# A change to a kernel

A Trainium2 kernel in raw Bass. Each change is traced through the code before it is run; then its result is given, and at the end why.

## The inputs

The reference program's inputs, by name, type and shape:

~~~text
L0_attn_x: float32 [32, 256, 128]
L0_attn_qkv_w: float32 [128, 384]
L0_attn_qkv_b: float32 [384]
L0_attn_rq_w: float32 [128, 32]
L0_attn_rq_b: float32 [32]
L0_attn_rkv_w: float32 [128, 64]
L0_attn_rkv_b: float32 [64]
L0_attn_rout_w: float32 [32, 128]
L0_attn_rout_b: float32 [128]
L0_attn_out_w: float32 [128, 128]
L0_attn_out_b: float32 [128]
L0_attn_gl_w: float32 [8, 1]
L0_attn_gr_w: float32 [8, 1]
L0_ffn_weight: float32 [128, 128]
L0_ffn_ln_gamma: float32 [128]
L0_ffn_ln_beta: float32 [128]
L1_attn_W_qkv: float32 [128, 384]
L1_attn_b_qkv: float32 [384]
L1_attn_W_out: float32 [128, 128]
L1_attn_b_out: float32 [128]
L1_attn_w_sur: float32 [128]
L1_attn_b_sur: float32 []
L1_attn_threshold: float32 []
L1_ffn_w1_w: float32 [512, 128]
L1_ffn_w1_s: float32 [512]
L1_ffn_w2_w: float32 [512, 128]
L1_ffn_w2_s: float32 [512]
L1_ffn_h1_w: float32 [512, 512]
L1_ffn_h1_s: float32 [512]
L1_ffn_h2_w: float32 [512, 512]
L1_ffn_h2_s: float32 [512]
L1_ffn_w3_w: float32 [128, 512]
L1_ffn_w3_s: float32 [128]
~~~

## The kernel

This version passes the check below. Parts that the changes do not touch are left out, as marked.

~~~python
from contextlib import ExitStack
import numpy as np
import concourse.bass as bass
from concourse import mybir
F32 = mybir.dt.float32
BF16 = mybir.dt.bfloat16
I32 = mybir.dt.int32
ALU = mybir.AluOpType
ACT = mybir.ActivationFunctionType
AX_X = mybir.AxisListType.X
P = 128
NB, T, D = 32, 256, 128
BLK = T // P
H, HD = 16, 8
HP = H // 2
NLAT, LH, LD = 64, 4, 32
POOL = T // NLAT
HID = 512
HC = HID // P
BANK = 512
# ... lines 21 to 23 left out
BIG = 1e30
SCALE = float(1.0 / np.sqrt(HD))
LN_EPS, FFN_LN_EPS, FFN_EPS, QB = 1e-5, 1e-3, 1e-5, 128.0
MIN_COSH = float(np.float32(1.0 + 1e-7))
PRE = 8
PRE_CHUNKS = NB * T // (P * PRE)
SCOLS = H * T + H * P
UNIT = 2 * BANK
UNITS = SCOLS // UNIT
def shape_constants():
    bf = np.dtype("bfloat16")
    q, k = np.arange(P)[:, None], np.arange(P)[None, :]
    c = {}
    c["ident"] = np.eye(P, dtype=np.float32)
    c["ident_bf"] = np.eye(P, dtype=bf)
    own = (k < q)
    first = own | ((q == 0) & (k == 0))
    prev = (k >= q) & (k >= 1)
    neg = lambda ok: np.where(ok, 0.0, -BIG)
# ... lines 43 to 49 stand in the diff
        chunk = (b * P + q) // POOL
        blocks.append(np.tile(neg((lat < chunk) | ((chunk == 0) & (lat == 0))), (1, LH)))
    c["winl"] = np.concatenate(blocks, 1).astype(bf)
    ok = (np.arange(P)[:, None] % NLAT) < np.arange(T)[None, :] // POOL
    c["winl_t"] = neg(ok).astype(bf)
    sel = np.zeros((P, H + LH // 2, P), np.float32)
    for h in range(H):
        sel[h, h, :] = 1
        sel[MLO + h, h, :] = 1
    for p in range(LH // 2):
        for e in range(2):
            sel[H + 2 * p + e, H + p, e * NLAT:(e + 1) * NLAT] = 1
            sel[MLO + H + 2 * p + e, H + p, e * NLAT:(e + 1) * NLAT] = 1
    c["sel"] = sel.astype(bf)
    rows = np.arange(P)[:, None, None] // NLAT
    heads = 2 * np.arange(LH // 2)[None, :, None] + rows
    c["lat_cols"] = (heads == (np.arange(LD) // (LD // LH))[None, None, :]).astype(np.float32)
    ones = np.zeros((P, LH // 2, 2 * LD), np.float32)
    ones[:, :, LD:LD + LH] = heads == np.arange(LH)[None, None, :]
    c["lat_ones"] = ones
    c["lat_rows"] = (np.arange(LD)[:, None] // (LD // LH) == np.arange(LH)[None, :]).astype(np.float32)
# ... lines 71 to 77 left out
    def __init__(self, sem, per=1, step=1, start=0):
        self.sem, self.per, self.step, self.start = sem, per, step, start
    def at(self, s, n=None):
        n = self.per if n is None else n
        each = self.per * self.step
        return s.t * each + (n * self.step + self.start - s.lag * each)
# ... lines 84 to 97 left out
        self.first, self.middle, self.last, self.end, self.out = (Sequence(t, LAG[n]) if n in phase.stages else None for n in LAG)
# ... lines 99 to 102 left out
class Buffer:
    def __init__(self, ap, uses, full, free):
        self.ap, self.uses, self.full, self.free = ap, uses, full, free
    def use(self, run, name):
        before = 0
# ... lines 108 to 113 left out
def nth(n, units):
    return sum((k in units) == (n in units) for k in range(n + 1))
class Use:
    def __init__(self, buffer, count):
        self.ap, self.full, self.free, self.count = buffer.ap, buffer.full, buffer.free, count
    def wait_free(self, pe):
        pe.wait_ge(self.free, self.count + 1)
    def wait_full(self, eng):
        eng.wait_ge(self.full, self.count + 1)
# ... lines 123 to 127 left out
def build(nc, A, out):
    ctx = ExitStack()
    with ctx:
        def sb(name, shape, dt=F32):
            return ctx.enter_context(nc.sbuf_tensor(name, list(shape), dt))
        def sem(name):
            return ctx.enter_context(nc.semaphore(name))
        ahead = []
        def sig(name, per=1, step=1, start=0):
            s = Signal(sem(name), per, step, start)
            if start:
                ahead.append(s)
# ... lines 140 to 146 stand in the diff
        w_qkv0, b_qk0, b_v0 = sb("w_qkv0", [P, 3 * D]), sb("b_qk0", [P, 2]), sb("b_v0", [P, D])
        w_rq, b_rq = sb("w_rq", [P, LD]), sb("b_rq", [LD, 1])
        w_rkv, b_rk, b_rv = sb("w_rkv", [P, 2 * LD]), sb("b_rk", [LD, 1]), sb("b_rv", [P, LD])
        w_rout, b_rout = sb("w_rout", [LD, D]), sb("b_rout", [P, D])
        w_out0, b_out0 = sb("w_out0", [P, D]), sb("b_out0", [P, D])
        gate_l, gate_r = sb("gate_l", [P, HD]), sb("gate_r", [P, HD])
        w_qs = sb("w_qs", [P, D])
        gam_col, bet_col = sb("gam_col", [P, 1]), sb("bet_col", [P, 1])
        w_qkv1, b_qk1, b_v1 = sb("w_qkv1", [P, 3 * D]), sb("b_qk1", [P, 2 * D]), sb("b_v1", [P, D])
# ... lines 156 to 158 left out
        h1t, h2t = sb("h1t", [P, HC, HID]), sb("h2t", [P, HC, HID])
# ... lines 160 to 170 left out
        def borrow(chunk_shape):
            nonlocal borrowed
            size = PRE_CHUNKS * int(np.prod(chunk_shape))
# ... lines 174 to 229 left out
        gated = zc[:, (UNITS - 1) * UNIT:UNITS * UNIT].rearrange("p (c t) -> p c t", c=HC)
        prob1 = zs
        y1 = local
        hid1, hid2, hid3 = (sb(n, [P, HC, T]) for n in ("hid1", "hid2", "hid3"))
        xatt, xold = sb("xatt", [P, BLK, D]), sb("xold", [P, BLK, D])
        scr = nc.dram_tensor("scr", [2, 2, P, len(SLOTS), T], BF16, kind="Internal").ap()
        pu = ctx.enter_context(nc.psum_tensor("pu", [P, 2, UNIT], F32))
        pav = ctx.enter_context(nc.psum_tensor("pav", [P, 2 * BANK], F32))
        pm = ctx.enter_context(nc.psum_tensor("pm", [P, 2, BANK], F32))
        F, M, L, E, O = "first", "middle", "last", "end", "out"
        MAX, MIN, EXP, COSH, SUB = ([f"{n}{u}" for u in range(UNITS)] for n in ("max", "min", "exp", "cosh", "sub"))
        uses = lambda stage, names: [(stage, n) for n in names]
        PAIRS = [use for u in range(UNITS) for use in ((M, EXP[u]), (L, COSH[u]))]
        UNIT_USES = [uses(M, MAX[0::2]) + uses(L, MIN[0::2]) + PAIRS[0::3] + uses(L, SUB[0::3]),
# ... lines 244 to 250 stand in the diff
        def buffer(name, ap, users):
            one = Buffer(ap, users, sem(name + "_full"), sig(name + "_free", start=1).sem)
            return {n: one for _, n in users}
        score_banks = buffer("unit0", pu[:, 0, :], UNIT_USES[0]) | buffer("unit1", pu[:, 1, :], UNIT_USES[1]) | buffer("av", pav[:, :], AV_USES)
        misc_banks = buffer("misc0", pm[:, 0, :], MISC_USES[0]) | buffer("misc1", pm[:, 1, :], MISC_USES[1])
        unit = avuse = lambda run, n: score_banks[n].use(run, n)
        misc = lambda run, n: misc_banks[n].use(run, n)
        loads = []
        consts_in, passed = sem("consts_in"), sem("passed")
# ... lines 260 to 277 left out
        masked0 = sig("masked0", UNITS + 1)
# ... lines 279 to 286 left out
        sqrt_done, ln_done, exp1_done, masked1 = (sig(n, UNITS) for n in ("sqrt_done", "ln_done", "exp1_done", "masked1"))
        SQUARED_BY_POOL, SUMMED_BY_POOL, SQUARED_LOG_BY_POOL = (1, 4), (4, 5), (2, 3, 5)
        sum_done = [sig("sum_done_dve", UNITS - len(SUMMED_BY_POOL)), sig("sum_done_pool", len(SUMMED_BY_POOL))]
        squared = [sig("squared_act", UNITS - len(SQUARED_BY_POOL)), sig("squared_pool", len(SQUARED_BY_POOL))]
        hid2_ready, hid3_ready, xold_ready = sig("hid2_ready"), sig("hid3_ready"), sig("xold_ready")
        sq_done = [sig("sq_done_act", UNITS - len(SQUARED_LOG_BY_POOL)), sig("sq_done_pool", len(SQUARED_LOG_BY_POOL))]
        sil_ready, hid1_ready = sig("sil_ready"), sig("hid1_ready")
        out_done = sig("out_done", 1, 16, start=1)
        dve_link = {F: sig("dve_first", DVE_LINKS[F]), M: sig("dve_middle", DVE_LINKS[M]), L: sig("dve_last", DVE_LINKS[L]), E: sig("dve_end", DVE_LINKS[E])}
        act_link = {M: sig("act_middle", 2), L: sig("act_last", 1)}
        pool_link = {F: sig("pool_first", 5)}
# ... lines 298 to 308 left out
        def links_of(eng, counters, run):
            seqs = {F: run.first, M: run.middle, L: run.last, E: run.end, O: run.out}
# ... lines 311 to 315 left out
                if phase.trips == 1:
                    iteration(Run(phase, phase.t0))
                else:
                    with eng.Fori(phase.t0, phase.t0 + phase.trips) as t:
                        iteration(Run(phase, t))
        block = ctx.enter_context(nc.Block())
        def row(ap, n=P):
            return ap.rearrange("(o n) -> o n", o=1).to_broadcast([n, ap.shape[0]])
# ... lines 324 to 330 stand in the diff
            (w_qkv0[:], A["L0_attn_qkv_w"]), (b_qk0[:], A["b_qk0_cols"]),
            (b_v0[:], row(A["L0_attn_qkv_b"][2 * D:3 * D])), (w_rq[:], A["L0_attn_rq_w"]), (b_rq[:], col(A["L0_attn_rq_b"])),
            (w_rkv[:], A["L0_attn_rkv_w"]), (b_rk[:], col(A["L0_attn_rkv_b"][0:LD])), (b_rv[:], row(A["L0_attn_rkv_b"][LD:2 * LD])),
            (w_rout[:], A["L0_attn_rout_w"]), (b_rout[:], row(A["L0_attn_rout_b"])), (w_out0[:], A["L0_attn_out_w"]),
            (b_out0[:], row(A["L0_attn_out_b"])), (gate_l[:], row(A["L0_attn_gl_w"].rearrange("a o -> (a o)"))),
            (gate_r[:], row(A["L0_attn_gr_w"].rearrange("a o -> (a o)"))), (w_tern, A["L0_ffn_weight"]),
            (gam_row, row(A["L0_ffn_ln_gamma"])), (bet_row, row(A["L0_ffn_ln_beta"])),
            (gam_col[:], col(A["L0_ffn_ln_gamma"])), (bet_col[:], col(A["L0_ffn_ln_beta"])),
# ... lines 339 to 341 left out
            (w1t[:], A["w1t"]), (w2t[:], A["w2t"]), (h1t[:], A["h1t"].rearrange("(c p) n -> p c n", p=P)),
# ... lines 343 to 351 left out
        def _(sp):
# ... lines 353 to 362 left out
            def stack(layer, s, run):
                sp.wait_ge(stacked[layer].sem, stacked[layer].at(s, 0))
                apart(sp)
                sp.wait_ge(parts_ready[layer].sem, parts_ready[layer].at(s))
                apart(sp)
                for side, cols in enumerate((slice(0, T), slice(T, 2 * T))):
                    for part in range(3):
                        slots = [n for n, pair in enumerate(SLOTS) if pair[side] == part]
                        step = slots[1] - slots[0]
                        sp.dma_start(scr[layer, side, :, slots[0]:slots[-1] + 1:step, :],
                                     bc(parts[:, part:part + 1, cols], [P, len(slots), T])).then_inc(scr_written[layer].sem, 16)
                sp.wait_ge(scr_written[layer].sem, scr_written[layer].at(s))
                apart(sp)
                if layer == 0 and run.middle is not None:
                    unit(run, f"exp{UNITS - 1}").wait_full(sp)
                    apart(sp)
                if layer == 1 and run.last is not None:
                    unit(run, f"cosh{UNITS - 1}").wait_full(sp)
                    apart(sp)
                half = P // 2
                for e in range(2):
                    sp.dma_start(q_st[layer][e * half:(e + 1) * half, :, e, :],
                                 scr[layer, 0].rearrange("(p e d) s t -> e (d s) p t", e=2, d=HD)[e]).then_inc(stacked[layer].sem, 16)
                sp.dma_start(k_st[layer][:], scr[layer, 1].rearrange("(p r) s t -> (r s) p t", p=HP)).then_inc(stacked[layer].sem, 16)
            def load_x(i):
                sp.dma_start(x[:], x_seq[bass.ds(i, 1)].rearrange("o p k d -> p (o k) d")).then_inc(x_in.sem, 16)
            def iteration(run):
# ... lines 390 to 392 left out
                if o:
                    misc(run, "yffn").wait_drained(sp)
# ... lines 395 to 409 left out
        def _(dve):
# ... lines 411 to 466 left out
            lim = float(np.float32(QB - FFN_EPS)) / QB
# ... lines 468 to 480 left out
            def moments(dst_st, dst_mv, dst_ve, src, eps, ready, link):
                for k in range(BLK):
                    last = V.bn_stats(dst_st[:, k, :], src[:, k, :])
# ... lines 484 to 488 left out
            def normed(dst, src, mvs, rstd, ready, s):
                dve.wait_ge(ready.sem, ready.at(s))
                for k in range(BLK):
                    last = V.tensor_scalar(dst[:, k, :], src[:, k, :], mvs[:, k, 0:1], rstd[:, k:k + 1], ALU.subtract, ALU.mult)
                return last
            def split1(m, link):
                dve.wait_ge(hi_ready[1].sem, hi_ready[1].at(m))
                link(V.tensor_tensor(resid[:], qk_t[:], parts[:, 0, :], ALU.subtract))
                link(V.tensor_copy(parts[:, 1, :], resid[:]))
                V.tensor_tensor(parts[:, 2, :], resid[:], parts[:, 1, :], ALU.subtract).then_inc(parts_ready[1].sem, 1)
            def head_norm(layer, use, dst, link, extra=None):
# ... lines 500 to 519 left out
            def latent_projections(run, f):
                u = misc(run, "rqkv")
# ... lines 522 to 527 left out
                V.tensor_tensor(rk_m[:], bc(rk_t[:].unsqueeze(1), [LD, LH, NLAT]), bc(lat_rows[:].unsqueeze(2), [LD, LH, NLAT]), ALU.mult).then_inc(rk_ready.sem, 1)
                V.tensor_tensor(rv_st[:, :, 0:LD], bc(rv[:].unsqueeze(1), [P, LH // 2, LD]), lat_cols[:], ALU.mult).then_inc(rv_ready.sem, 1)
# ... lines 530 to 554 left out
            def remote_bias(run):
                u = misc(run, "rem")
# ... lines 557 to 570 left out
            def layer0_out(run, m):
                u = misc(run, "y0")
# ... lines 573 to 577 left out
            def importance(l, link):
                dve.wait_ge(xs1_ready.sem, xs1_ready.at(l))
                link(V.tensor_reduce(out=imp[:], in_=xs1, axis=AX_X, op=ALU.add))
                V.tensor_scalar(imp[:], imp[:], b_sur[:], None, ALU.add).then_inc(imp_ready.sem, 1)
# ... lines 582 to 595 left out
            def sinh_series(m, link):
# ... lines 597 to 599 left out
                coefficients = [1.0 / np.prod(np.arange(2, 2 * k + 2, dtype=np.float64)) for k in (5, 4, 3, 2, 1)]
# ... lines 601 to 604 left out
            def embedding(m, link):
                dve.wait_ge(exps_ready.sem, exps_ready.at(m))
                V.tensor_tensor(ctime[:], epos[:], eneg[:], ALU.add)
                link(V.tensor_tensor(sfac[:], epos[:], eneg[:], ALU.subtract))
                link(V.scalar_tensor_tensor(sfac[:], sfac[:], 0.5, rnom[:], ALU.mult, ALU.mult), apart)
                link(V.copy_predicated(sfac[:], small[:].bitcast(I32), poly[:]))
                link(V.tensor_tensor(sfac[:], sfac[:], ksign[:], ALU.mult))
                e3 = emb[:].rearrange("p k (h d) -> p (k h) d", d=HD)
                link(V.tensor_tensor(e3, u_qk[:].rearrange("p k (h d) -> p (k h) d", d=HD), bc(sfac[:].unsqueeze(2), [P, NV, HD]), ALU.mult))
                V.tensor_scalar(e3[:, :, 0:1], ctime[:].unsqueeze(2), 0.5, None, ALU.mult).then_inc(emb_ready.sem, 1)
# ... lines 615 to 619 left out
            def clamp_minima(run):
                unit(run, f"min{UNITS - 1}").wait_drained(dve)
                V.tensor_scalar(zmin[:], zmin[:], MIN_COSH, None, ALU.max).then_inc(zmin_ready.sem, 1)
            def clamp_cosh(run, n):
                u = unit(run, f"cosh{n}")
                u.wait_full(dve)
                if n == UNITS - 1:
# ... lines 627 to 631 left out
            def sum_cosh(l, n):
                c = slice(n * UNIT, (n + 1) * UNIT)
                dve.wait_ge(sqrt_done.sem, sqrt_done.at(l, n + 1))
                V.tensor_tensor(zc[:, c], zc[:, c], zs[:, c], ALU.add).then_inc(sum_done[0].sem, 1)
            def least_squares(l, link):
                dve.wait_ge(zln_ready.sem, zln_ready.at(l))
                z3 = zd[:].rearrange("p (k h) -> p k h", k=BLK)
                link(V.scalar_tensor_tensor(nmax[1][:], z3, -1.0, z3, ALU.mult, ALU.mult))
                link(V.tensor_copy(nmax2[1][:, :, 0:H], nmax[1][:]))
                V.tensor_tensor(nmax2[1][:, :, MLO:MLO + H], nmax[1][:], nmax2[1][:, :, 0:H], ALU.subtract).then_inc(nmax_ready[1].sem, 1)
            def shift(run, l, n):
# ... lines 643 to 645 left out
                u = unit(run, f"sub{n}")
# ... lines 647 to 661 left out
            def output(run, o):
                u = misc(run, "yffn")
                dve.wait_ge(xold_ready.sem, xold_ready.at(o))
                u.wait_full(dve)
                V.tensor_tensor(xold[:], u.ap[:, 0:T].rearrange("p (k d) -> p k d", k=BLK), xold[:], ALU.add).then_inc(u.free, 1)
            def iteration(run):
# ... lines 668 to 671 left out
                for n in range(UNITS):
                    if m:
                        heads_reduced(unit(run, f"max{n}"), n, nblocks, ALU.max, True)
                    if f and n == 1:
                        dve.wait_ge(x_in.sem, x_in.at(f))
                        moments(st, mv, ve, x, LN_EPS, var0, link[F])
                if m:
                    latent_maxima(run, m, link[M])
                for n in range(UNITS):
                    if l:
                        heads_reduced(unit(run, f"min{n}"), n, zblocks, ALU.min, False)
                    if e and n == 1:
                        head_norm(1, avuse(run, "avT1"), y1, link[E], spike)
# ... lines 685 to 688 left out
                if f:
                    pool_tokens(run, f, link[F])
                for n in range(UNITS):
                    if l:
                        clamp_cosh(run, n)
                    if m and n == 2:
                        latent_out(run)
                    if m and n == 4:
                        latent_norm(run, link[M])
                if m:
                    remote_bias(run)
                if f:
# ... lines 701 to 722 stand in the diff
                    moments(st1, mv1, ve1, x1, LN_EPS, var1, link[M])
                if l:
                    shift(run, l, 0)
                if m:
                    normed(xn1, x1, mv1, rs1, rstd1, m).then_inc(xn1_ready.sem, 1)
                if l:
                    shift(run, l, 1)
                if e:
                    hidden3(run, 1)
                if m:
# ... lines 733 to 748 stand in the diff
        @block.gpsimd
        def _(pool):
            G = nc.gpsimd
            RMAX, RADD = bass.bass_isa.ReduceOp.max, bass.bass_isa.ReduceOp.add
            pool.wait_ge(zeros_set, 2)
            pool.sem_inc(pre_scale, 2)
            STEPS = 6
            with pool.Fori(0, PRE_CHUNKS // 2) as c:
                for k in range(2):
# ... lines 758 to 782 left out
            def power(dst, src, var, done, s):
                pool.wait_ge(var.sem, var.at(s))
                G.tensor_tensor(dst[:], src[:], mhalf[:, 0:BLK], ALU.pow).then_inc(done.sem, 1)
# ... lines 786 to 804 left out
            def hidden1(l):
                pool.wait_ge(sil_ready.sem, sil_ready.at(l))
                G.tensor_tensor(hid1[:], hid1[:], gated, ALU.mult).then_inc(hid1_ready.sem, 1)
# ... lines 808 to 813 left out
            def clip_input(run, f):
                if run.middle:
                    misc(run, "y0").wait_drained(pool)
# ... lines 817 to 822 left out
            def window(run, n):
                unit(run, f"exp{n}").wait_drained(pool)
# ... lines 825 to 836 left out
            def window_edge(m):
                pool.wait_ge(masked0.sem, masked0.at(m, UNITS))
# ... lines 839 to 842 left out
            def gate_remote(run):
                misc(run, "rem").wait_drained(pool)
                G.tensor_tensor(d4(gr), d4(remote), bc(gate_r[:].unsqueeze(1), [P, BLK * H, HD]), ALU.mult).then_inc(gr_ready.sem, 1)
            def sum_cosh(l, n):
                c = slice(n * UNIT, (n + 1) * UNIT)
                pool.wait_ge(sqrt_done.sem, sqrt_done.at(l, n + 1))
                G.tensor_tensor(zc[:, c], zc[:, c], zs[:, c], ALU.add).then_inc(sum_done[1].sem, 1)
# ... lines 850 to 853 left out
            def square_cosh(run, l, n):
                c = slice(n * UNIT, (n + 1) * UNIT)
                unit(run, f"cosh{n}").wait_drained(pool)
                G.tensor_tensor(zs[:, c], zc[:, c], zc[:, c], ALU.mult).then_inc(squared[1].sem, 1)
# ... lines 858 to 864 left out
            def iteration(run):
# ... lines 866 to 871 left out
                if f:
                    power(rs, ve, var0, rstd0, f)
                    normed(f)
                    power_again(f, link[F])
                    normed_again(f)
                if l:
                    if e:
                        avuse(run, "av1").wait_full(pool)
                    apart(pool)
                    G.tensor_copy(v_st[1][:, :, :, 0:HD], v_new[:].rearrange("p k (h d) -> p k h d", d=HD)).then_inc(v1_ready.sem, 1)
                if l:
                    hidden1(l)
                if f:
                    split0(f, link[F])
# ... lines 886 to 896 stand in the diff
                    G.tensor_tensor(x1res[:], x1[:], bc(b_out1[:].unsqueeze(1), [P, BLK, D]), ALU.add).then_inc(x1res_ready.sem, 1)
                if l:
                    for n in SUMMED_BY_POOL:
                        sum_cosh(l, n)
                if m:
                    power(rs1, ve1, var1, rstd1, m)
                if l:
                    square(l, 2)
# ... lines 905 to 924 left out
        def _(act):
            S = nc.scalar
            for dst, src in loads:
                act.dma_start(dst, src).then_inc(consts_in, 16)
# ... lines 929 to 949 left out
            def hi_part(layer, other, s):
                if other:
                    act.wait_ge(scr_written[1 - layer].sem, scr_written[1 - layer].at(other))
                S.activation(parts[:, 0, :], qk_t[:], ACT.Copy).then_inc(hi_ready[layer].sem, 1)
# ... lines 954 to 962 left out
            def copied(u, dst, src):
                u.wait_full(act)
                S.activation(dst, src, ACT.Copy).then_inc(u.free, 1)
# ... lines 966 to 969 left out
            def weights0(run, n):
                u = unit(run, f"exp{n}")
# ... lines 972 to 979 left out
            def norm_exps(m, link):
                act.wait_ge(mink_ready.sem, mink_ready.at(m))
                link(S.activation(lnw[:], mink[:], ACT.Ln))
                S.activation(rnom[:], lnw[:], ACT.Exp, scale=-0.5)
                link(S.activation(nom[:], lnw[:], ACT.Exp, scale=0.5))
                S.activation(epos[:], nom[:], ACT.Exp)
                S.activation(eneg[:], nom[:], ACT.Exp, scale=-1.0).then_inc(exps_ready.sem, 1)
            def operands1(run, m):
                u = misc(run, "embT")
                u.wait_full(act)
                if run.first:
                    act.wait_ge(parts_ready[0].sem, parts_ready[0].at(run.first))
                S.activation(qk_t[:], u.ap, ACT.Copy).then_inc(u.free, 1)
                u.wait_drained(act)
                hi_part(1, run.first, m)
            def silu(run, l, c):
# ... lines 996 to 998 left out
                S.activation(hid1[:, c, :], u.ap[:, 0:T], ACT.Silu, scale=s1[:, c:c + 1]).then_inc(u.free, 1)
# ... lines 1000 to 1009 left out
            def gelu(layer, done):
                flat = layer[:].rearrange("p c t -> p (c t)")
                S.activation(flat, flat, ACT.Gelu).then_inc(done.sem, 1)
            def square_cosh(run, n):
                c = slice(n * UNIT, (n + 1) * UNIT)
                unit(run, f"cosh{n}").wait_drained(act)
                S.activation(zs[:, c], zc[:, c], ACT.Square).then_inc(squared[0].sem, 1)
# ... lines 1017 to 1020 left out
            def root(l, n):
                c = slice(n * UNIT, (n + 1) * UNIT)
                done = squared[n in SQUARED_BY_POOL]
                act.wait_ge(done.sem, done.at(l, nth(n, SQUARED_BY_POOL)))
                S.activation(zs[:, c], zs[:, c], ACT.Sqrt, bias=minus1[:]).then_inc(sqrt_done.sem, 1)
# ... lines 1026 to 1037 left out
            def weights1(run, n):
                c = slice(n * UNIT, (n + 1) * UNIT)
                unit(run, f"sub{n}").wait_drained(act)
                S.activation(prob1[:, c], zc[:, c], ACT.Exp, scale=-SCALE).then_inc(exp1_done.sem, 1)
            def iteration(run):
                f, m, l, e, o = run.first, run.middle, run.last, run.end, run.out
                link = links_of(act, act_link, run)
                if o:
                    misc(run.before(), "f3_0").wait_drained(act)
                    misc(run.before(), "f3_1").wait_drained(act)
                    gelu(hid3, hid3_ready)
# ... lines 1049 to 1071 left out
                if m:
                    latent_weights(run)
                for n in range(UNITS + 1):
                    if m and n < UNITS:
                        weights0(run, n)
                    if m and n == UNITS:
                        u = misc(run, "latT")
                        copied(u, lat_t[:], u.ap[0:LD, 0:T])
                    if l and n and n - 1 not in SQUARED_BY_POOL:
# ... lines 1081 to 1093 stand in the diff
                    importance_exp(l)
                if m:
                    gate_exp(m)
                if e:
                    hidden(run, "f3", 0, hid3, g2)
                if l:
                    u = misc(run, "mT1")
                    copied(u, m_t[1][:], u.ap.bitcast(BF16)[:, 0:T])
                if m:
                    u = misc(run, "mixT")
# ... lines 1104 to 1106 left out
                        log(l, n)
                        square_log(l, n)
                    log(l, 2)
                if m:
                    u = misc(run, "x1T")
                    copied(u, xn1_t[:], u.ap[:, 0:T])
                if l:
                    log(l, 3)
                    weights1(run, 0)
# ... lines 1116 to 1131 stand in the diff
                for one in link.values():
                    one.end()
            phases(act, iteration)
        @block.tensor
        def _(pe):
            PE = nc.tensor
            pe.wait_ge(weights_ready, 1)
            def scores_by_query(u, layer, n, masks):
                u.wait_free(pe)
                per = 4 if n < 2 else 2
                width = BANK // per
                q = slice(0, P) if n < 2 else slice(P, T)
                for b in range(2):
                    bank = u.ap[:, b * BANK:(b + 1) * BANK]
                    for s in range(per):
# ... lines 1147 to 1154 stand in the diff
            def scores_by_key(u, layer, n, scores, shifts):
                u.wait_free(pe)
                for b in range(2):
                    if n < 4:
                        pairs, keys, queries, width = [2 * n + b], slice(0, P), slice(0, T), 2 * T
                    else:
                        pairs, keys, queries, width = [4 * (n - 4) + 2 * b, 4 * (n - 4) + 2 * b + 1], slice(P, T), slice(P, T), 2 * P
                    products = []
                    for s, hp in enumerate(pairs):
                        o, w = b * BANK + s * width, width // 2
                        if scores:
                            products.append((u.ap[:, o:o + width], k_st[layer][:, hp, keys], q_st[layer][:, hp, :, queries]))
                        if shifts:
                            products += [(u.ap[:, o + e * w:o + (e + 1) * w], sel[:, 2 * hp + e, :], m_t[layer][:, queries]) for e in range(2)]
                    for k, (dst, a, b_) in enumerate(products):
                        last = PE.matmul(dst, a, b_, start=(k == 0), stop=(k == len(products) - 1))
                last.then_inc(u.full, 1)
            def attend(use, layer, prob, groups=range(4)):
                if 0 in groups:
                    use.wait_free(pe)
                for v in groups:
                    for g in range(4):
                        h = 4 * v + g
                        PE.matmul(use.ap[32 * g:32 * g + 32, v * T:(v + 1) * T], v_st[layer][:, 0, h, :], prob[:, h * T:(h + 1) * T], start=True, stop=False)
                    for g in range(4):
                        h = 4 * v + g
                        last = PE.matmul(use.ap[32 * g:32 * g + 32, v * T + P:(v + 1) * T], v_st[layer][:, 1, h, :],
                                         prob[:, H * T + h * P:H * T + (h + 1) * P], start=False, stop=True)
                if 3 in groups:
                    last.then_inc(use.full, 1)
            def attended_t(use_t, layer):
                use_t.wait_free(pe)
                for k in range(BLK):
                    for v in range(4):
                        last = PE.transpose(use_t.ap[:, k * BANK + v * P:k * BANK + (v + 1) * P], o_t[:, v, k * P:(k + 1) * P], ident[:])
                last.then_inc(use_t.full, 1)
            def transposed(u, srcs):
                u.wait_free(pe)
                for n, src in enumerate(srcs):
                    last = PE.transpose(u.ap[:, n * P:(n + 1) * P], src, ident[:])
                last.then_inc(u.full, 1)
            def maxima_t(u, layer, s):
                pe.wait_ge(nmax_ready[layer].sem, nmax_ready[layer].at(s))
                u.wait_free(pe)
                for k in range(BLK):
                    last = PE.transpose(u.ap.bitcast(BF16)[:, k * P:(k + 1) * P], nmax2[layer][:, k, :], ident_bf[:])
                last.then_inc(u.full, 1)
            def project0(run):
# ... lines 1203 to 1205 left out
                PE.matmul(u.ap[:, 0:T], w_qkv0[:, 0:D], xn_t[:], start=True, stop=True)
                PE.matmul(u.ap[:, T:2 * T], w_qkv0[:, D:2 * D], xn_t[:], start=True, stop=True).then_inc(u.full, 1)
            def project_latent(run, f):
                u = misc(run, "rqkv")
                u.wait_free(pe)
                pe.wait_ge(pooled_ready.sem, pooled_ready.at(f))
                PE.matmul(u.ap[0:LD, 0:T], w_rq[:], xn_t[:], start=True, stop=True)
                PE.matmul(u.ap[0:LD, T:T + NLAT], w_rkv[:, 0:LD], pooled[:, 0, :], start=True, stop=True)
                PE.matmul(u.ap[:, T + NLAT:T + NLAT + LD], pooled[:].rearrange("p a l -> p (a l)"), w_rkv[:, LD:2 * LD], start=True, stop=True).then_inc(u.full, 1)
            def project_values0(run):
                u = misc(run, "v")
                u.wait_free(pe)
                for k in range(BLK):
                    last = PE.matmul(u.ap[:, k * P:(k + 1) * P], xn_t[:, k * P:(k + 1) * P], w_qkv0[:, 2 * D:3 * D], start=True, stop=True)
                last.then_inc(u.full, 1)
            def latent_scores(run, m):
# ... lines 1222 to 1224 left out
                for k in range(BLK):
                    PE.matmul(u.ap[:, k * T:(k + 1) * T], rq_t[:, k * P:(k + 1) * P], rk_m[:].rearrange("p h l -> p (h l)"), start=(k == 0), stop=False)
                PE.matmul(u.ap, ident_bf[:], winl[:], start=False, stop=True).then_inc(u.full, 1)
            def latent_scores_t(run):
# ... lines 1229 to 1231 left out
                for p in range(LH // 2):
                    PE.matmul(u.ap[:, p * T:(p + 1) * T], rk_m[:, 2 * p:2 * p + 2, :].rearrange("p h l -> p (h l)"), rq_t[:], start=(p == 0), stop=False)
                    PE.matmul(u.ap[:, p * T:(p + 1) * T], sel[:, H + p, :], m_t[0][:], start=False, stop=False)
                    last = PE.matmul(u.ap[:, p * T:(p + 1) * T], ident_bf[:], winl_t[:], start=False, stop=(p == LH // 2 - 1))
                last.then_inc(u.full, 1)
            def latent_attend(run, m):
# ... lines 1238 to 1241 left out
                for p in range(LH // 2):
                    last = PE.matmul(u.ap[0:2 * LD, 0:T], rv_st[:, p, :], prob_l[:, p, :], start=(p == 0), stop=(p == LH // 2 - 1))
                last.then_inc(u.full, 1)
            def latent_tokens(run):
# ... lines 1246 to 1249 left out
                for k in range(BLK):
                    last = PE.transpose(u.ap[:, k * 2 * LD:(k + 1) * 2 * LD], lo_t[:, k * P:(k + 1) * P], ident[0:2 * LD, 0:2 * LD])
                last.then_inc(u.full, 1)
            def latent_back(run):
# ... lines 1254 to 1256 left out
                for k in range(BLK):
                    last = PE.transpose(u.ap[0:LD, k * P:(k + 1) * P], lat[:, k, :], ident[:])
                last.then_inc(u.full, 1)
            def latent_project(run):
                misc(run, "latT").wait_drained(pe)
                u = misc(run, "rem")
                u.wait_free(pe)
                for k in range(BLK):
                    last = PE.matmul(u.ap[:, k * D:(k + 1) * D], lat_t[:, k * P:(k + 1) * P], w_rout[:], start=True, stop=True)
                last.then_inc(u.full, 1)
            def mixed_t(run, m):
                pe.wait_ge(mixed_ready.sem, mixed_ready.at(m))
                transposed(misc(run, "mixT"), [mixed[:, 0, :], mixed[:, 1, :]])
            def layer0_out(run, m):
                misc(run, "mixT").wait_drained(pe)
                u = misc(run, "y0")
                u.wait_free(pe)
                pe.wait_ge(xq_ready.sem, xq_ready.at(m))
                for k in range(BLK):
                    c = slice(k * P, (k + 1) * P)
                    PE.matmul(u.ap[:, c], out_t[:, c], w_out0[:], start=True, stop=False)
                    last = PE.matmul(u.ap[:, c], xq_t[:, c], w_qs[:], start=False, stop=True)
                last.then_inc(u.full, 1)
            def project1(run, m):
                pe.wait_ge(xn1_ready.sem, xn1_ready.at(m))
                transposed(misc(run, "x1T"), [xn1[:, 0, :], xn1[:, 1, :]])
                misc(run, "x1T").wait_drained(pe)
                for k, name in enumerate(("qkv1a", "qkv1b")):
                    u = misc(run, name)
                    u.wait_free(pe)
                    PE.matmul(u.ap[:, 0:3 * D], xn1_t[:, k * P:(k + 1) * P], w_qkv1[:], start=True, stop=True).then_inc(u.full, 1)
            def feed1(run, c):
                u = misc(run, f"f1_{c}")
                u.wait_free(pe)
# ... lines 1291 to 1304 stand in the diff
                for k in range(BLK):
                    c = slice(k * P, (k + 1) * P)
                    for n in range(HC):
                        last = PE.matmul(u.ap[:, c], hid3[:, n, c], w3t[:, n, :], start=(n == 0), stop=(n == HC - 1))
                last.then_inc(u.full, 1)
            def outputs_t(run):
                avuse(run, "avT1").wait_drained(pe)
                transposed(misc(run, "yT"), [y1[:, 0, :], y1[:, 1, :]])
            def output(run):
                misc(run, "yT").wait_drained(pe)
                u = misc(run, "y1")
                u.wait_free(pe)
                for k in range(BLK):
                    c = slice(k * P, (k + 1) * P)
                    last = PE.matmul(u.ap[:, c], out_t[:, c], w_out1[:], start=True, stop=True)
                last.then_inc(u.full, 1)
# ... lines 1321 to 1327 stand in the diff
                maxima(0, 1)
                if l:
                    feed1(run, 0)
                    feed1(run, 1)
                maxima(2)
                if e:
                    pe.wait_ge(v1_ready.sem, v1_ready.at(e))
                    pe.wait_ge(masked1.sem, masked1.at(e))
# ... lines 1336 to 1348 left out
                minima(0)
                if m:
                    maxima_t(misc(run, "mT"), 0, m)
                minima(1)
# ... lines 1353 to 1355 left out
                minima(2)
                if e:
                    outputs_t(run)
                minima(3)
                if f:
                    project0(run)
                minima(4)
                if e:
                    output(run)
                minima(5)
                if m:
                    latent_scores_t(run)
                for n in range(UNITS):
                    if m:
                        scores_by_key(unit(run, f"exp{n}"), 0, n, True, True)
                    if l:
                        scores_by_key(unit(run, f"cosh{n}"), 1, n, True, False)
                    if m and n == 1:
                        latent_attend(run, m)
                    if m and n == 3:
                        latent_tokens(run)
                    if m and n == 5:
                        latent_back(run)
                if m:
# ... lines 1380 to 1388 stand in the diff
                if f:
# ... lines 1390 to 1395 stand in the diff
                if l:
                    maxima_t(misc(run, "mT1"), 1, l)
                if m:
                    mixed_t(run, m)
                if l:
                    misc(run, "mT1").wait_drained(pe)
                shifts(0)
                if m:
                    layer0_out(run, m)
                shifts(1)
                if e:
                    feed(run, "f3", 1, h2t, hid2)
                if m:
                    project1(run, m)
# ... lines 1410 to 1420 stand in the diff
       "L0_attn_rout_b", "L0_attn_out_w", "L0_attn_out_b", "L0_attn_gl_w", "L0_attn_gr_w", "L0_ffn_weight", "L0_ffn_ln_gamma",
       "L0_ffn_ln_beta", "L1_attn_W_qkv", "L1_attn_b_qkv", "L1_attn_W_out", "L1_attn_b_out", "L1_attn_w_sur", "L1_attn_b_sur",
       "L1_attn_threshold", "L1_ffn_w1_s", "L1_ffn_w2_s", "L1_ffn_h1_s", "L1_ffn_h2_s", "L1_ffn_w3_s"]
_COLUMNS = ("L1_ffn_w1_s", "L1_ffn_w2_s", "L1_ffn_h1_s", "L1_ffn_h2_s")
_TRANSPOSED = {"w1t": "L1_ffn_w1_w", "w2t": "L1_ffn_w2_w", "h1t": "L1_ffn_h1_w", "h2t": "L1_ffn_h2_w", "w3t": "L1_ffn_w3_w"}
def kernel(**inputs):
    import concourse.bacc as bacc
    from concourse.bass_utils import run_bass_kernel_spmd
    nc = bacc.Bacc("TRN2", target_bir_lowering=False, num_devices=1)
    arrays, A = {}, {}
    laid = {n: np.ascontiguousarray(inputs[n]).reshape(inputs[n].shape or (1,)) for n in _IN}
    laid |= {n: np.ascontiguousarray(np.asarray(inputs[src]).T) for n, src in _TRANSPOSED.items()}
    laid["b_qk0_cols"] = np.ascontiguousarray(np.asarray(inputs["L0_attn_qkv_b"])[:2 * D].reshape(2, P).T)
    laid |= {n + "_cols": np.ascontiguousarray(laid.pop(n).reshape(HC, P).T) for n in _IN if n in _COLUMNS}
# ... lines 1435 to 1442 left out
~~~

## The check

Each version is built for the chip and then run in the instruction-level simulator with its race detector on. The run must end, and the outputs must be finite and agree with the reference within bounds. A version can fail by a data race, a semaphore race, a deadlock, NaN or inf, wrong values, a read of memory that it has not written, or a refusal by the build. The simulator fills memory that was never written with NaN and refuses most reads of bytes that still belong to an earlier tile. The race detector takes semaphore waits and drains, with what follows from them, as order. Queue order serves between TensorE's matmuls and transposes, except in the row-tile case below; on another engine it does not order a compute instruction's write after an earlier compute instruction's read, whatever the distance. It also counts as data races, when nothing orders them, two engines on one PSUM bank and 32-partition quadrant, reads included; two matmuls from different row tiles of one tiling mode into one bank and quadrant; and two Pool instructions in which different Q7 cores both read or both write the same 16 partitions, the cores being counted from each operand's start partition. A wait on an engine's compute instruction covers its earlier compute instructions. Most reads of SBUF or PSUM bytes last written under another tensor's name are refused, padding included.

## Change 1, to the kernel above

~~~diff
--- before.py
+++ after.py
@@ -43,7 +43,6 @@
     c["win0"] = np.tile(neg(first), (1, 4)).astype(bf)
     c["win1"] = np.concatenate([neg(prev), neg(own)], 1).astype(bf)
     c["cau0"] = np.tile(-neg(k <= q), (1, 4)).astype(bf)
-    c["cau1"] = np.concatenate([np.zeros((P, P)), -neg(k <= q)], 1).astype(bf)
     lat = np.arange(NLAT)[None, :]
     blocks = []
     for b in range(BLK):
@@ -140,7 +139,7 @@
             return s
         ident, ident_bf = sb("ident", [P, P]), sb("ident_bf", [P, P], BF16)
         win0, win1 = sb("win0", [P, BANK], BF16), sb("win1", [P, T], BF16)
-        cau0, cau1 = sb("cau0", [P, BANK], BF16), sb("cau1", [P, T], BF16)
+        cau0 = sb("cau0", [P, BANK], BF16)
         winl, winl_t = sb("winl", [P, BANK], BF16), sb("winl_t", [P, T], BF16)
         sel = sb("sel", [P, H + LH // 2, P], BF16)
         lat_cols, lat_rows = sb("lat_cols", [P, LH // 2, LD]), sb("lat_rows", [LD, LH])
@@ -244,7 +243,7 @@
                      uses(M, MAX[1::2]) + uses(L, MIN[1::2]) + PAIRS[1::3] + uses(L, SUB[1::3])]
         MISC_ORDER = uses(L, ["f1_0", "f1_1", "f1_2", "f1_3"]) + [
                       (M, "lmax"), (M, "mT"), (F, "xT"), (E, "yT"), (F, "qk"), (E, "y1"), (M, "lexp"), (M, "lo"), (M, "loT"), (M, "latT"),
-                      (M, "rem"), (F, "rqkv"), (O, "yffn"), (F, "v"), (E, "f3_0"), (L, "mT1"), (M, "mixT"), (M, "y0"),
+                      (M, "rem"), (F, "rqkv"), (F, "v"), (O, "yffn"), (E, "f3_0"), (L, "mT1"), (M, "mixT"), (M, "y0"),
                       (E, "f3_1"), (M, "x1T"), (M, "qkv1a"), (M, "qkv1b"), (L, "f2_0"), (L, "f2_1"), (M, "embT")]
         MISC_USES = [MISC_ORDER[0::2], MISC_ORDER[1::2]]
         AV_USES = uses(E, ["av1", "avT1"]) + PAIRS[2::3] + uses(M, ["av0", "avT0"]) + uses(L, SUB[2::3])
@@ -324,7 +323,7 @@
         def col(ap):
             return ap.rearrange("(p o) -> p o", o=1)
         for name, dst in (("ident", ident), ("ident_bf", ident_bf), ("win0", win0), ("win1", win1), ("cau0", cau0),
-                          ("cau1", cau1), ("winl", winl), ("winl_t", winl_t), ("sel", sel), ("lat_cols", lat_cols), ("lat_rows", lat_rows),
+                          ("winl", winl), ("winl_t", winl_t), ("sel", sel), ("lat_cols", lat_cols), ("lat_rows", lat_rows),
                           ("lat_ones", rv_st)):
             loads.append((dst[:], A[name]))
         loads += [
@@ -701,22 +700,25 @@
                     latent_projections(run, f)
                 if l:
                     sum_minima(l)
-                if o:
-                    output(run, o)
-                if l:
-                    for n in range(4):
+                    for n in range(2):
                         sum_cosh(l, n)
-                    importance(l, link[L])
                 if m:
                     head_norm(0, avuse(run, "avT0"), local, link[M])
                     avuse(run, "avT0").wait_drained(dve)
                     gate_logits(m, link[M])
                 if f:
                     values0(run, f)
+                if l:
+                    sum_cosh(l, 2)
+                if o:
+                    output(run, o)
+                if l:
+                    sum_cosh(l, 3)
+                    importance(l, link[L])
+                    least_squares(l, link[L])
                 if m:
                     mix(m, link[M])
                 if l:
-                    least_squares(l, link[L])
                     spikes(l, link[L])
                 if m:
                     layer0_out(run, m)
@@ -733,16 +735,15 @@
                     projections1(run, m, link[M])
                 if m:
                     sinh_series(m, link[M])
+                    embedding(m, link[M])
                 if l:
                     shift(run, l, 2)
-                if m:
-                    embedding(m, link[M])
-                if l:
                     shift(run, l, 3)
+                if m:
+                    split1(m, link[M])
+                if l:
                     shift(run, l, 4)
                     shift(run, l, 5)
-                if m:
-                    split1(m, link[M])
                 for one in link.values():
                     one.end()
             phases(dve, iteration)
@@ -886,11 +887,13 @@
                 for n in range(UNITS):
                     if m:
                         window(run, n)
-                    if l and n in SQUARED_BY_POOL:
+                    if l and n == SQUARED_BY_POOL[0]:
                         square_cosh(run, l, n)
                 if m:
                     window_edge(m)
                     gate_remote(run)
+                if l:
+                    square_cosh(run, l, SQUARED_BY_POOL[1])
                 if l:
                     if e:
                         misc(run, "y1").wait_drained(pool)
@@ -1081,13 +1084,13 @@
                         square_cosh(run, n - 1)
                 if l:
                     minima_root(l, link[L])
-                    for n in range(4):
+                    for n in range(2):
                         root(l, n)
                 if m:
                     copied(avuse(run, "av0"), o_t[:].rearrange("p v t -> p (v t)"), pav[:, :])
                 if l:
-                    root(l, 4)
-                    root(l, 5)
+                    for n in range(2, UNITS):
+                        root(l, n)
                 S.preload_act_table_set(LOG_EXP)
                 if l:
                     minima_log(l)
@@ -1116,16 +1119,16 @@
                     weights1(run, 1)
                     log(l, 4)
                     square_log(l, 4)
+                if m:
+                    norm_exps(m, link[M])
+                if l:
                     log(l, 5)
-                if m:
-                    norm_exps(m, link[M])
-                if l:
                     hidden(run, "f2", 0, hid2, g1)
+                if m:
+                    operands1(run, m)
+                if l:
                     weights1(run, 2)
                     hidden(run, "f2", 1, hid2, g1)
-                if m:
-                    operands1(run, m)
-                if l:
                     weights1(run, 3)
                     weights1(run, 4)
                     weights1(run, 5)
@@ -1147,8 +1150,11 @@
                         h = (8 * n if n < 2 else 4 * (n - 2)) + per * b + s
                         PE.matmul(bank[:, s * width:(s + 1) * width], q_st[layer][:, h // 2, h % 2, q], k_st[layer][:, h // 2, 0:width],
                                   start=(s == 0), stop=False)
-                    mask = masks[0 if n < 2 else 1]
+                    mask = masks[0 if n < 2 or layer else 1]
                     wide = mask.shape[1]
+                    if n >= 2 and layer:
+                        last = PE.matmul(bank.rearrange("p (h k) -> p h k", k=T)[:, :, P:T], ident_bf[:], masks[0][:, 0:2 * P], start=False, stop=True)
+                        continue
                     for o in range(0, BANK, wide):
                         last = PE.matmul(bank[:, o:o + wide], ident_bf[:], mask[:], start=False, stop=(o + wide == BANK))
                 last.then_inc(u.full, 1)
@@ -1291,14 +1297,16 @@
                 w = slice(c * P, (c + 1) * P)
                 PE.matmul(u.ap[:, 0:T], w1t[:, w], xn1_t[:], start=True, stop=True)
                 PE.matmul(u.ap[:, T:2 * T], w2t[:, w], xn1_t[:], start=True, stop=True).then_inc(u.full, 1)
-            def feed(run, name, a, w, src):
+            def feed(run, name, a, w, src, chunks=(0, 1)):
                 u = misc(run, f"{name}_{a}")
-                u.wait_free(pe)
-                for c in range(2):
+                if 0 in chunks:
+                    u.wait_free(pe)
+                for c in chunks:
                     o = 2 * a + c
                     for k in range(HC):
                         last = PE.matmul(u.ap[:, c * T:(c + 1) * T], w[:, k, o * P:(o + 1) * P], src[:, k, :], start=(k == 0), stop=(k == HC - 1))
-                last.then_inc(u.full, 1)
+                if 1 in chunks:
+                    last.then_inc(u.full, 1)
             def feed_out(run):
                 u = misc(run, "yffn")
                 u.wait_free(pe)
@@ -1321,7 +1329,7 @@
             def iteration(run):
                 f, m, l, e, o = run.first, run.middle, run.last, run.end, run.out
                 maxima = lambda *units: [scores_by_query(unit(run, f"max{n}"), 0, n, (win0, win1)) for n in units if m]
-                minima = lambda *units: [scores_by_query(unit(run, f"min{n}"), 1, n, (cau0, cau1)) for n in units if l]
+                minima = lambda *units: [scores_by_query(unit(run, f"min{n}"), 1, n, (cau0,)) for n in units if l]
                 shifts = lambda *units: [scores_by_key(unit(run, f"sub{n}"), 1, n, False, True) for n in units if l]
                 if m:
                     pe.wait_ge(stacked[0].sem, stacked[0].at(m))
@@ -1380,9 +1388,6 @@
                     latent_project(run)
                 if f:
                     project_latent(run, f)
-                if o:
-                    pe.wait_ge(hid3_ready.sem, hid3_ready.at(o))
-                    feed_out(run)
                 if m:
                     pe.wait_ge(masked0.sem, masked0.at(m))
                     attend(avuse(run, "av0"), 0, prob0)
@@ -1390,6 +1395,9 @@
                     project_values0(run)
                 if m:
                     attended_t(avuse(run, "avT0"), 0)
+                if o:
+                    pe.wait_ge(hid3_ready.sem, hid3_ready.at(o))
+                    feed_out(run)
                 if e:
                     pe.wait_ge(hid2_ready.sem, hid2_ready.at(e))
                     feed(run, "f3", 0, h2t, hid2)
@@ -1410,11 +1418,13 @@
                 shifts(2, 3)
                 if l:
                     pe.wait_ge(hid1_ready.sem, hid1_ready.at(l))
-                    for a in range(2):
-                        feed(run, "f2", a, h1t, hid1)
+                    feed(run, "f2", 0, h1t, hid1)
+                    feed(run, "f2", 1, h1t, hid1, [0])
                 if m:
                     pe.wait_ge(emb_ready.sem, emb_ready.at(m))
                     transposed(misc(run, "embT"), [emb[:, 0, 0:D], emb[:, 1, 0:D], emb[:, 0, D:2 * D], emb[:, 1, D:2 * D]])
+                if l:
+                    feed(run, "f2", 1, h1t, hid1, [1])
                 shifts(4, 5)
             phases(pe, iteration)
 _IN = ["L0_attn_x", "L0_attn_qkv_w", "L0_attn_qkv_b", "L0_attn_rq_w", "L0_attn_rq_b", "L0_attn_rkv_w", "L0_attn_rkv_b", "L0_attn_rout_w",
~~~

### Trace

1. Hunks in order.
 - h1–h2, h4: constant, tile and load of `cau1` go.
 - h3: `MISC_ORDER` swaps `yffn` and `v`, so `v` goes to misc0 and `yffn` to misc1.
 - h5: DVE `output`, `sum_cosh`, `importance` and `least_squares` move.
 - h6: DVE `embedding` precedes `shift` 2, and `split1` precedes `shift` 4.
 - h7: Pool squares unit 4 after `window_edge` and `gate_remote`.
 - h8: ACT copies `av0` after roots 0–1.
 - h9: ACT `norm_exps` precedes `log(l, 5)`, and `operands1` precedes `weights1(run, 2)`.
 - h10, h12: the layer-1 mask comes from `cau0` through a strided PSUM output.
 - h11, h14: `feed` is split by chunk around `embT`.
 - h13: PE `feed_out` follows `attended_t`.

2. Do the mask values survive? The old `cau1` was 128 zero columns, then `-neg(k <= q)`. For n>=2, layer 1, per=2, width=256, so each bank holds two heads of 256 keys. The new matmul writes `bank.rearrange("p (h k) -> p h k", k=T)[:, :, P:T]`, which is columns 128–255 and 384–511. Its moving operand `masks[0][:, 0:2 * P]` is two copies of the same 128-column tile. Columns 0–127 and 256–383 formerly received +0 and now receive nothing, so the sums are equal.

3. Are the bits right in that bank? `start=(s == 0)` clears the bank once. Score matmul s=0 fills 0–255 and s=1 fills 256–511, so every column of the mask output is already written and the mask adds. The Trainium skill's PSUM page makes the flags act per zone and column, with the closing flag having no effect on hardware; there an unmasked half without a closing matmul of its own therefore loses nothing. The old code also put `stop=True` only on its second mask half.

4. Is the operand form legal? The output is [128, 2, 128], the moving side [128, 256]: 256 elements each, inside one bank, partition dim first. `scores_by_key` already pairs a flat output with a multi-dimensional moving operand; the reverse pairing is new, and the Trainium skill does not say how the builder compares shapes. Contiguous runs of 128 fp32 meet the hardware rules. `last` is set before `continue` for b=0 and b=1, so `last.then_inc(u.full, 1)` takes the b=1 mask and fires once.

5. Does anyone still index `masks[1]` for layer 1? `mask = masks[0 if n < 2 or layer else 1]` gives 0 for layer 1. Layer 0 keeps `(win0, win1)`. For n<2, layer 1, wide=512, giving one mask matmul as before. No printed line still reads `cau1`.

6. Bank rotation. With the swap, misc0 runs ... `loT`, `rem`, `v`, `f3_0`, `mixT`, `f3_1`, `qkv1a`, `f2_0`, `embT`; misc1 runs ... `latT`, `rqkv`, `yffn`, `mT1`, `y0`, `x1T`, `qkv1b`, `f2_1`. PE issue order is now `rem`, `rqkv`, av0, `v`, avT0, `yffn`, `f3_0`, `mT1`, `mixT`, `y0`, and so on. Each bank's order matches, in the full-phase trip and, since absent stages are only dropped, in the first and last trips.

7. Could `yffn` close a cycle? PE: `feed_out` waits for `rqkv` freed, which DVE does in `latent_projections`, earlier. DVE `output` now follows `head_norm(0)`, `gate_logits`, `values0` and `sum_cosh(l, 2)`. `head_norm` needs avT0, from ACT's copy of `av0` after roots 0 and 1; root 1 needs Pool's square 1, inside the window loop. `values0` needs `v`, whose bank waits on `remote_bias`, earlier on DVE. `sum_cosh` 2 needs root 2, after the copy. `mT1` needs `yffn` freed and `nmax_ready[1]`; `output` precedes `least_squares` on DVE. No cycle in printed lines. SP's lines around its `yffn` wait are left out.

8. Is `hid3` overwritten before the later `feed_out` reads it? ACT rewrites it in `hidden(run, "f3", 0, hid3, g2)`. PE issues `f3_0` after `feed_out`, and the skill's TensorE page states that matmuls complete in program order, so a wait for `f3_0` covers the reads provided `hidden` waits for full; its body is left out. The relative PE order is unchanged.

9. Pool square 4. `squared[1]` still counts units 1 then 4, so root 4's `nth` value 2 is reached by the right instruction. Does `gate_remote` depend on root 4? It needs `rem` drained by DVE `remote_bias`, after the clamp loop. PE's `latent_project` needs `latT`, copied by ACT in its loop's n=UNITS turn; that loop holds `square_cosh` for non-Pool units and no root. Root 4 stands after all that. No cycle. `zc` unit 4 is next rewritten by Pool `sum_cosh`, which waits `sqrt_done` for unit 4, itself after the square.

10. `least_squares` before `mix`. It waits `zln_ready`; presumably ACT's `minima_log` supplies it, whose body is left out. That call comes before `importance_exp`, and DVE `importance` precedes `least_squares`. `gate_exp`, which `mix` presumably consumes, follows `importance_exp`; DVE has already issued its `importance` and `gate_logits`. Consistent. `importance` now reads `xs1` after `head_norm`, `gate_logits` and `output`; the declaration of `xs1` is left out, so an alias with their destinations cannot be ruled out here.

11. `embT` between the chunks. PE: `f2_0`; `f2_1` chunk 0 (waits `qkv1b` freed); wait `emb_ready`; `embT` waits `f2_0` freed; chunk 1; `full`. ACT: `norm_exps`, `log` 5, `hidden` f2_0, `operands1`, `weights1` 2, `hidden` f2_1. DVE: `projections1`, `sinh_series`, `embedding`, shifts 2 and 3, `split1`, shifts 4 and 5. `embedding` needs only `norm_exps`; `embT` needs `hidden` f2_0; `operands1` needs `embT`; `weights1(2)` needs shift 2, which needs `embedding` finished and PE's `shifts(2, 3)`, already issued. `split1` needs `hi_ready[1]` from `operands1`, before `weights1(2)`. PE's `shifts(4, 5)` wait for units 1 and av, released by shifts 1 and 2. Closed.

12. Does chunk 1 without `wait_free` damage chunk 0? Chunk 1's `start` at k=0 clears misc1's bits, but chunk 0's accumulation has ended and its data stay. `embT` is in misc0, so nothing else touches misc1, and ACT reads only after `full`.

13. `norm_exps` now precedes `log(l, 5)`. Could `mink_ready` depend on log 5? If Pool made it after squaring unit 5's log, there would be a hang. `projections1` and `sinh_series`, both DVE, come before `shift` 2, with no log-5 dependence visible; the line that increments `mink_ready` is left out.

14. DVE adjacency: `embedding` directly follows `sinh_series`. `poly` is read by `copy_predicated` only after two links; a wait on an engine's compute instruction covers its earlier compute instructions, so the read is ordered. Link counts per trip are unchanged because whole functions moved. `split1` keeps its waits: `operands1` still takes `parts_ready[0]` and `hi_part` the `scr_written` wait before `hi_ready[1]`, covering `resid` and `parts`.

15. Weighing. No printed line yields a fault. The remaining doubts are the unseen producer of `mink_ready`, the `xs1` storage, and the shape pairing of step 4. The riskiest new access is the strided mask accumulation, closed by the `start=(s == 0)` score matmuls that write all 512 columns first. The forecast is a pass.

Verdict before the run: it passes the check (chance of passing: 82 in 100).

### Result

The version passed the check.

## Why change 1 passed

A near version failed with a data race:

~~~text
RaceCondition: Single-core race (core 0)
WRITE(hid3) without proper synchronization with prior op READ(hid3) which is PE instruction #1150, but this WRITE is only synchronized with PE instructions through #1149.
Prior Instruction I-6344 :  PE Matmult wait:S[misc0_free]>=50 out=[dt.float32@pm_set:[[1024, 128], [1, 128]]] in=[dt.float32@w3t_set:[[512, 128], [1, 128]], dt.float32@hid3_set:[[1024, 128], [1, 128]]] start_tensor_calc=True stop_tensor_calc=False tile_size=(128, 128) tile_position=(0, 0) 
[cut]
~~~

From that version to this one:

~~~diff
--- before.py
+++ after.py
@@ -244,5 +244,5 @@
         MISC_ORDER = uses(L, ["f1_0", "f1_1", "f1_2", "f1_3"]) + [
                       (M, "lmax"), (M, "mT"), (F, "xT"), (E, "yT"), (F, "qk"), (E, "y1"), (M, "lexp"), (M, "lo"), (M, "loT"), (M, "latT"),
-                      (M, "rem"), (F, "rqkv"), (F, "v"), (E, "f3_0"), (O, "yffn"), (L, "mT1"), (M, "mixT"), (M, "y0"),
+                      (M, "rem"), (F, "rqkv"), (F, "v"), (O, "yffn"), (E, "f3_0"), (L, "mT1"), (M, "mixT"), (M, "y0"),
                       (E, "f3_1"), (M, "x1T"), (M, "qkv1a"), (M, "qkv1b"), (L, "f2_0"), (L, "f2_1"), (M, "embT")]
         MISC_USES = [MISC_ORDER[0::2], MISC_ORDER[1::2]]
@@ -711,9 +711,10 @@
                 if l:
                     sum_cosh(l, 2)
+                if o:
+                    output(run, o)
+                if l:
                     sum_cosh(l, 3)
                     importance(l, link[L])
                     least_squares(l, link[L])
-                if o:
-                    output(run, o)
                 if m:
                     mix(m, link[M])
@@ -1395,10 +1396,10 @@
                 if m:
                     attended_t(avuse(run, "avT0"), 0)
+                if o:
+                    pe.wait_ge(hid3_ready.sem, hid3_ready.at(o))
+                    feed_out(run)
                 if e:
                     pe.wait_ge(hid2_ready.sem, hid2_ready.at(e))
                     feed(run, "f3", 0, h2t, hid2)
-                if o:
-                    pe.wait_ge(hid3_ready.sem, hid3_ready.at(o))
-                    feed_out(run)
                 if l:
                     maxima_t(misc(run, "mT1"), 1, l)
~~~

The weak place is `hid3`. PE's `feed_out` reads it with `hid3[:, n, c]`, and ACT rewrites it in `hidden(run, "f3", 0, hid3, g2)`. The change moves `feed_out` later on PE, but still ahead of `feed(run, "f3", 0, h2t, hid2)`. A wait on the `f3_0` full semaphore therefore also covers the `feed_out` reads. The rule is the check's: a wait on an engine's compute instruction covers its earlier compute instructions. The TensorE page agrees, since matmuls complete in program order.

The near version issued `f3_0` first and `feed_out` after it. Its message says the `hid3` write is synchronized only through PE #1149, while the read is #1150. The named matmul reads `w3t` and `hid3` with start True and stop False after a wait on `misc0_free`, which fits the first matmul of `feed_out`. #1149 is then likely the last matmul of `f3_0`, and the writer likely `hidden`; the message names no writer and that body is left out.

`MISC_ORDER` was changed along with it. With `f3_0` ahead, `yffn` had index 18 and so misc0, as in the message. Now `yffn` has index 17 (misc1) and `f3_0` has 18 (misc0), the order in which PE issues them. The kernel before the change also issued `feed_out` before `f3_0`.

On a chip. No chip run of this version is shown, and a pass in the simulator leaves that open.

The trace in hindsight. The forecast was right. Step 8 decided it: it asked whether `hid3` is overwritten before the later `feed_out` reads it, and closed this on PE issuing `f3_0` after `feed_out`, the very order the near version broke. Step 6's bank lists recount correctly. Step 1 mislabels hunks: the diff has 15, `feed_out` moves in the 13th and 14th, and the `feed` split around `embT` is in the 11th and 15th, not the 14th. The slip changes no conclusion.

Step 15 ranked the strided mask as the riskiest access, while the near version's run shows the `hid3` order was a live risk too. Steps 8, 10 and 13 rested in part on left-out lines: the body of `hidden`, the storage of `xs1` and the producer of `mink_ready`. The pass settles for the simulator that the build took step 4's shape pairing and that no alias of step 10 did harm there and step 13's hang did not occur.

To carry over. When a matmul group that reads a buffer is moved on PE, find the PE instruction whose completion the buffer's next writer on another engine waits for. Check that the reads are still issued before it, and that the shared-bank use order follows the new issue order.
